# A change to a kernel

A Trainium2 kernel in raw Bass. Each change is traced through the code before it is run; then its result is given, and at the end why.

## The inputs

From the reference program:

~~~python
kernel_name = 'mk_cond_resid_d2_seqx_r8_9a8d7d'
~~~

The reference program's inputs, by name, type and shape:

~~~text
x: float32 [128, 32, 256]
itok_Bx257_0_4111: int32 [128, 257]
itok_B_37_3939: int32 [128]
itok_B_0_7: int32 [128]
fside_8xS_0: float32 [8, 32]
L0_cond_Wq: float32 [256, 256]
L0_cond_Wk: float32 [128, 256]
L0_cond_Wv: float32 [128, 256]
L0_cond_Wo: float32 [256, 256]
L0_cond_q_norm_scale: float32 [32]
L0_cond_k_norm_scale: float32 [32]
L0_cond_k_blocks: float32 [4112, 4, 16, 32]
L0_cond_v_blocks: float32 [4112, 4, 16, 32]
L1_cond_weights: float32 [8, 32, 32]
~~~

## The kernel

This version passes the check below. Parts that the changes do not touch are left out, as marked.

~~~python
from contextlib import ExitStack
import concourse.bass as bass
from concourse import mybir
ALU = mybir.AluOpType
ACT = mybir.ActivationFunctionType
AX = mybir.AxisListType.X
F32 = mybir.dt.float32
BF16 = mybir.dt.bfloat16
I32 = mybir.dt.int32
I16 = mybir.dt.int16
P = 128
B, T, D = 128, 32, 256
G, M, HD = 4, 2, 32
HALF = HD // 2
GH = G * HD
BLOCK = 16
NBLK = 257
CBLK = 16 * NBLK
WINDOW = 128
TILES = B * T // P
SEEN_AT = 7
BT = P // T
ROW = 2 * GH
PAIR = 2
NR = 80
WIN = PAIR * NR
NSUB = 8
NW = 3
JW = WINDOW // BLOCK + 3
RB = BLOCK // PAIR
RING = 8
LAG = 1
GT = 4
NGRP = TILES // GT
SCALE = float(D) ** -0.5
EPS = 1e-6
BIG = 2.0 ** 100
MISS = 131072.0
MAGIC = 12582912.0
INV2PI = 0.15915494309189535
TWO_PI = (6.28125, 0.00193500518798828125, 3.019915981956753e-07)
HALF_PI = 1.5707963267948966
PI_IN = 3.1415925
CONST_COLS = [("iota", NBLK), ("upos", WIN), ("inv", HALF), ("jwin", JW), ("tcol", 1), ("batch", 1), ("oprow", RB), ("eps", 1),
              ("ident", P), ("dmask", T), ("blk1", P), ("bdm", BT), ("earlier", 5 * P)]
CO = {}
NCONST = 0
for _name, _w in CONST_COLS:
    CO[_name] = (NCONST, NCONST + _w)
    NCONST += _w
def attention_kernel(nc, xT, x, table, p0, p0T, subj, wkvT, wqT, woT, qs, ks, cache, wsub, consts, sel4, out):
    blk_dram = nc.dram_tensor("block_scratch", [B, JW], F32, kind="Internal").ap()
    ws_dram = nc.dram_tensor("subject_scratch", [B, HD * (HD + 1)], F32, kind="Internal").ap()
    merged = nc.dram_tensor("merged_blocks", [B * NW * BLOCK, ROW], F32, kind="Internal").ap()
    mask_dram = nc.dram_tensor("mask_scratch", [TILES, T, BT, WIN], BF16, kind="Internal").ap()
    with ExitStack() as ctx:
        def sb(name, shape, dt=F32):
            return ctx.enter_context(nc.sbuf_tensor(name, shape, dt))
        def sem(name):
            return ctx.enter_context(nc.semaphore(name))
        bank = [ctx.enter_context(nc.psum_tensor(f"bank{i}", [P, 512], F32)) for i in range(8)]
        cst = sb("cst", [P, NCONST])
        sel4_sb = sb("sel4_sb", [BT, P])
        wkv = sb("wkv", [P, 2, 2 * GH])
        wq = sb("wq", [P, 2, 2 * GH])
        wo = sb("wo", [P, M, D])
        qs_sb = sb("qs_sb", [P, HD])
        ks_sb = sb("ks_sb", [P, HD])
        tab_i = sb("tab_i", [P, NBLK], I32)
# ... lines 70 to 112 left out
        minus_sn = ang
        ccss = {w: (sb(f"cc_{w}", [P, TILES, HD]), sb(f"ss_{w}", [P, TILES, HD])) for w in "kq"}
        mask = [sb(f"mask{i}", [P, BT, WIN], BF16) for i in range(2)]
        wsg = sb("wsg", [P, TILES, HD + 1])
        sq = sb("sq", [P, 2, GT * 2 * GH])
        ra = sb("ra", [P, 2, GT * 2 * GH])
        ssum = sb("ssum", [P, 2, GT * 8])
        rms = sb("rms", [P, 2, GT * 8])
        rin = sb("rin", [P, 2, GT * 8])
        nrm_rb = sb("nrm_rb", [P, 2, 2, GT * 2 * GH])
        nrm, rb = nrm_rb[:, 0, :, :], nrm_rb[:, 1, :, :]
        wall = ra[:, :, :].rearrange("p k n -> p (k n)")[:, 0:HD * (HD + 1)]
        qT = sb("qT", [P, TILES, M, P])
        kv_all = sb("kv_all", [P, RING, PAIR, 2, GH])
# ... lines 127 to 140 left out
        xin = [a[:, 0:D] for a in (tab, junk)]
        x1 = [nrm[:, i, 0:D] for i in range(2)]
        ob = [nrm[:, i, D:2 * D] for i in range(2)]
        wbd = [sb(f"wbd{i}", [P, BT, HD]) for i in range(2)]
        def c(name):
            return cst[:, CO[name][0]:CO[name][1]]
        ident = c("ident")
        cst_in = sem("cst_in")
# ... lines 149 to 153 left out
        wrow_in = sem("wrow_in")
        blk_in = [sem(f"blk_in{i}") for i in range(2)]
        blk_out = [sem(f"blk_out{w}") for w in range(NW)]
        subj_in = sem("subj_in")
        ws_got = sem("ws_got")
        ws_stored = sem("ws_stored")
        mask_out = sem("mask_out")
        mask_in = [sem(f"mask_in{i}") for i in range(2)]
# ... lines 162 to 174 left out
        dst_ps = sem("dst_ps")
        sidx_rdy = sem("sidx_rdy")
        bounds_rdy = sem("bounds_rdy")
        mrow_rdy = sem("mrow_rdy")
# ... lines 179 to 181 left out
        sin_done = sem("sin_done")
        rope_rdy = sem("rope_rdy")
        zeroed = sem("zeroed")
        proj_done = sem("proj_done")
        sq_done = sem("sq_done")
        ss_done = sem("ss_done")
        rms_done = sem("rms_done")
        rin_done = sem("rin_done")
        nrm_done = sem("nrm_done")
        vcopy = sem("vcopy")
        ra_done = sem("ra_done")
        rb_done = sem("rb_done")
        rope_done = sem("rope_done")
        qt_ps = sem("qt_ps")
        qt_done = sem("qt_done")
        scat = sem("scat")
        old_in = [sem(f"old_in{i}") for i in range(RING)]
        win_in = [sem(f"win_in{i}") for i in range(RING)]
        gcur_done = sem("gcur_done")
        pool_passed = sem("pool_passed")
        dve_passed = sem("dve_passed")
        kt_ps = sem("kt_ps")
        kt_done = sem("kt_done")
        s_done = sem("s_done")
        sm_done = sem("sm_done")
        exp_done = sem("exp_done")
        pt_ps = sem("pt_ps")
        pt_done = sem("pt_done")
        pv_done = sem("pv_done")
        rinv_done = sem("rinv_done")
        rdiag_done = sem("rdiag_done")
        r_done = sem("r_done")
        rbc_done = sem("rbc_done")
        on_done = sem("on_done")
        wo_done = sem("wo_done")
        x1_done = sem("x1_done")
        l1_done = sem("l1_done")
        ob_done = sem("ob_done")
        qbd_done = sem("qbd_done")
        wbd_done = sem("wbd_done")
        x_in = [sem(f"x_in{i}") for i in range(2)]
        o_out = [sem(f"o_out{i}") for i in range(2)]
        block = ctx.enter_context(nc.Block())
        NB1 = 2 * NGRP
        proj_bank = [(bank[a], bank[a + 1]) for a in (0, 2, 6)]
        def alone(eng, sem_):
            eng.sem_inc(sem_, 1)
        def runs(emit):
            def driver(eng):
                emit(0, True, False)
                with eng.Fori(1, B // 8 - 1) as it:
                    emit(it, False, False)
                emit(B // 8 - 1, False, True)
            return driver
        @block.sync
        def _(sp):
            sp.dma_start(tab_i[:, :], table).then_inc(idx_in, 16)
            sp.dma_start(p0_i[:, 0:1], p0.rearrange("(b o) -> b o", o=1)).then_inc(idx_in, 16)
            sp.dma_start(subj_i[:, :], subj.rearrange("(b o) -> b o", o=1)).then_inc(subj_in, 16)
            sp.dma_start(cst[:, :], consts).then_inc(cst_in, 16)
            def load_xt(grp):
                sp.dma_start(qT[:, grp * GT:(grp + 1) * GT, :, :], xT[:, grp * GT:(grp + 1) * GT, :, :]).then_inc(xt_in[grp], 16)
            load_xt(0)
            load_xt(1)
            sp.wait_ge(blk_rdy, 1)
            sp.dma_start(blk_dram, blkw[:, :]).then_inc(blk_stored, 16)
            sp.wait_ge(blk_stored, 16)
            sp.dma_start(wrow[:, :, :].rearrange("p b j -> p (b j)"),
                         blk_dram.rearrange("b j -> (b j)").partition_broadcast(P)).then_inc(wrow_in, 16)
            load_xt(2)
            sp.wait_ge(ws_got, 16)
            sp.dma_start(ws_dram, wall).then_inc(ws_stored, 16)
            sp.wait_ge(ws_stored, 16)
            for q in range(BT):
                sp.dma_start(wsg[q * HD:(q + 1) * HD, :, :],
                             ws_dram.rearrange("(i q) (c e) -> q c i e", q=BT, c=HD)[q]).then_inc(ws_in, 16)
            sp.wait_ge(blk_in[1], 16)
            load_xt(3)
            sp.wait_ge(blk_out[0], 16)
            load_xt(4)
            sp.wait_ge(blk_out[2], 16)
            for grp in range(5, NGRP):
                load_xt(grp)
            sp.wait_ge(mask_out, 16 * BT)
            def load_mask(tile, k):
                for g in range(G):
                    sp.dma_start(mask[k][g * T:(g + 1) * T, :, :].rearrange("t q w -> t (q w)"),
                                 mask_dram[bass.ds(tile, 1), :, :, :].rearrange("i t q w -> (i t) (q w)"))\
                        .then_inc(mask_in[k], 16)
            def load_x(tile, k):
                sp.dma_start(xin[k][:, :], x[bass.ts(tile, P), :]).then_inc(x_in[k], 16)
            def step(it, first, last_):
                for k in range(2):
                    tile = it * 2 + k
                    if not last_:
                        sp.wait_ge(sm_done, tile * 4 + 4)
                        load_mask(tile + 2, k)
                        sp.wait_ge(x1_done, tile + 1)
                        load_x(tile + 2, k)
                    sp.wait_ge(ob_done, tile + 1)
                    sp.dma_start(out[bass.ts(tile, P), :], ob[k][:, :]).then_inc(o_out[k], 16)
            for k in range(2):
                load_mask(k, k)
                load_x(k, k)
            runs(step)(sp)
            for k in range(2):
                sp.wait_ge(o_out[k], 16 * (TILES // 2))
        @block.gpsimd
        def _(pool):
            pool.wait_ge(subj_in, 16)
            pool.indirect_dma_start(wall, None, wsub, bass.IndirectOffsetOnAxis(ap=subj_i[:, :], axis=0),
                                    bounds_check=NSUB - 1, oob_is_err=False).then_inc(ws_got, 16)
            for i in range(2):
                pool.memset(qbd[i][:, :, :, :], 0.0).then_inc(zeroed, 1)
                pool.wait_ge(zeroed, 2 * i + 1)
                pool.memset(pT[i][64:P, :, :, :], 0.0).then_inc(zeroed, 1)
                pool.wait_ge(zeroed, 2 * i + 2)
            pool.memset(kv_all[64:P, :, :, :, :], 0.0).then_inc(zeroed, 1)
            pool.wait_ge(zeroed, 5)
            def fetch_blocks(i, w):
                pool.indirect_dma_start(blk_st[i], None, cache.rearrange("(r a) c -> r (a c)", a=BLOCK),
                                        bass.IndirectOffsetOnAxis(ap=blk_i[:, w:w + 1], axis=0),
                                        bounds_check=CBLK - 1, oob_is_err=False).then_inc(blk_in[i], 16)
            def store_blocks(i, w):
                pool.wait_ge(blk_in[i], 16)
                pool.dma_start(merged.rearrange("(b w o) c -> b w (o c)", w=NW, o=BLOCK)[:, w, :], blk_st[i])\
                    .then_inc(blk_out[w], 16)
            pool.wait_ge(blk_rdy, 1)
            fetch_blocks(0, 0)
            pool.wait_ge(wrow_in, 16)
            fetch_blocks(1, 2)
            store_blocks(0, 0)
            def tables(w, sc_):
                cc, ss = ccss[w]
                lo_b, hi_b = (sc_[:, h * HALF:(h + 1) * HALF].rearrange("p (o d) -> p o d", o=1)
                              .broadcast_to([P, TILES, HALF]) for h in range(2))
                pool.tensor_tensor(cc[:, :, 0:HALF], cs[:, :, :], lo_b, ALU.mult)
                pool.tensor_tensor(cc[:, :, HALF:HD], cs[:, :, :], hi_b, ALU.mult)
                pool.tensor_tensor(ss[:, :, 0:HALF], minus_sn[:, :, :], hi_b, ALU.mult)
                pool.tensor_tensor(ss[:, :, HALF:HD], sn[:, :, :], lo_b, ALU.mult).then_inc(rope_rdy, 1)
            pool.wait_ge(scales_rdy, 1)
            pool.wait_ge(sin_done, 3)
            tables("k", ks_sb)
            store_blocks(1, 2)
            store_blocks(1, 1)
            tables("q", qs_sb)
            def scatter(i):
                pool.indirect_dma_start(merged, bass.IndirectOffsetOnAxis(ap=sidx[:, i:i + 1], axis=0), kvn[:, i, :], None,
                                        bounds_check=B * NW * BLOCK - 1, oob_is_err=False).then_inc(scat, 16)
            def rope_a(grp, k, w, heads, cnt):
                pool.wait_ge(nrm_done, cnt + 1)
                n = GT * heads * HD
                a = nrm[:, k, 0:n].rearrange("p (t h d) -> p t h d", t=GT, h=heads)
                cc = ccss[w][0][:, bass.ts(grp, GT), :].rearrange("p t (o d) -> p t o d", o=1).broadcast_to([P, GT, heads, HD])
                pool.tensor_tensor(ra[:, k, 0:n].rearrange("p (t h d) -> p t h d", t=GT, h=heads), a, cc, ALU.mult)\
                    .then_inc(ra_done, 1)
            pool.wait_ge(rope_rdy, 2)
            pool.wait_ge(ws_stored, 16)
            sent = 0
            for grp in range(2 * NGRP):
                if grp >= 2:
                    pool.wait_ge(rope_done, grp - 1)
                if grp < NGRP:
                    rope_a(grp, grp % 2, "k", G, grp)
                else:
                    rope_a(grp - NGRP, grp % 2, "q", 2 * G, grp)
                if grp == 2:
                    for w in range(NW):
                        pool.wait_ge(blk_out[w], 16)
                    pool.wait_ge(sidx_rdy, 1)
                goal = 2 * (grp - 2) if 2 < grp <= NGRP else 12 + (5 * (grp - NGRP) + 1) // 2 if grp > NGRP else 0
                for i in range(sent, min(TILES, goal)):
                    if i % GT == 0:
                        pool.wait_ge(rope_done, i // GT + 1)
                        pool.wait_ge(vcopy, 2 * (i // GT) + 2)
                    scatter(i)
                sent = max(sent, goal)
            for i in range(sent, TILES):
                scatter(i)
            def gather_old(index, k):
                pool.indirect_dma_start(kv[k][0:NR, :, :, :].rearrange("p a b c -> p (a b c)"), None,
                                        cache.rearrange("(r a) c -> r (a c)", a=PAIR),
                                        bass.IndirectOffsetOnAxis(ap=index, axis=0),
                                        bounds_check=CBLK * RB - 1, oob_is_err=False).then_inc(old_in[k], 16)
            def gather_new(index, k):
                pool.indirect_dma_start(kv[k][0:NR, :, :, :].rearrange("p a b c -> p (a b c)"), None,
                                        merged.rearrange("(r a) c -> r (a c)", a=PAIR),
                                        bass.IndirectOffsetOnAxis(ap=index, axis=0),
                                        bounds_check=B * NW * RB - 1, oob_is_err=False).then_inc(win_in[k], 16)
            pool.wait_ge(gidx_rdy, 1)
            pool.wait_ge(zeroed, 5)
            for n in range(4):
                gather_old(gidx[:, 0, n:n + 1], n)
            pool.wait_ge(scat, 16 * TILES)
            for n in range(RING - LAG):
                pool.wait_ge(old_in[n], 16)
                gather_new(gidx[:, 1, n:n + 1], n)
                if n + 4 < RING:
                    gather_old(gidx[:, 0, n + 4:n + 5], n + 4)
            def step(it, first, last_):
                for k in range(2):
                    tile = it * 2 + k
                    if not last_:
                        pool.wait_ge(gcur_done, tile + 1)
                    for j in range(4):
                        if not last_:
                            pool.wait_ge(pv_done, tile * 4 + (j + 1))
                            alone(pool, pool_passed)
                            gather_old(gcur[k][:, 0, j:j + 1], 4 * k + j)
                        if last_ and (k == 1 or j >= LAG):
                            continue
                        kn, jn = (k, j - LAG) if j >= LAG else (1 - k, j + 4 - LAG)
                        pool.wait_ge(old_in[4 * kn + jn], 16 * (it + (1 if kn > k else 2)))
                        alone(pool, pool_passed)
                        gather_new(gidx[:, 1, 4 + jn:5 + jn] if first and kn > k else gcur[kn][:, 1, jn:jn + 1], 4 * kn + jn)
            runs(step)(pool)
        @block.scalar
        def _(act):
            act.dma_start(small_i[:, 0, :], p0T).then_inc(small_in, 16)
            act.dma_start(sel4_sb[:, :], sel4).then_inc(small_in, 16)
            act.dma_start(wkv[:, :, :], wkvT.rearrange("(c p) n -> p c n", p=P)).then_inc(w_in, 16)
            act.dma_start(wq[:, :, :], wqT.rearrange("(c p) n -> p c n", p=P)).then_inc(w_in, 16)
            act.dma_start(wo[:, :, :], woT.rearrange("(m p) n -> p m n", p=P)).then_inc(w_in, 16)
            act.dma_start(qs_sb[:, :], qs.partition_broadcast(P)).then_inc(w_in, 16)
            act.dma_start(ks_sb[:, :], ks.partition_broadcast(P)).then_inc(w_in, 16)
            u2 = c("upos").rearrange("p (e n) -> p e n", e=PAIR)
            NLOW = WINDOW // PAIR
            def masks(tiles):
                for i in tiles:
                    nc.scalar.activation(mrow[:, i, :, 0:NLOW], u2[:, :, 0:NLOW], ACT.Relu, bias=lo[:, i:i + 1], scale=-BIG)
                    nc.scalar.activation(mrow[:, i, :, NLOW:NR], u2[:, :, NLOW:NR], ACT.Relu, bias=hi[:, i:i + 1], scale=BIG)\
                        .then_inc(mrow_rdy, 1)
            def store_masks():
                act.wait_ge(mrow_rdy, TILES)
                for q in range(BT):
                    act.dma_start(mask_dram[:, :, q, :].rearrange("i t w -> t i w"),
                                  mrow[q * T:(q + 1) * T, :, :, :].rearrange("p i e n -> p i (e n)")).then_inc(mask_out, 16)
# ... lines 419 to 426 left out
            def root(grp_cnt, k, n):
                act.wait_ge(ss_done, grp_cnt + 1)
                nc.scalar.activation(rms[:, k, 0:n], ssum[:, k, 0:n], ACT.Sqrt, bias=c("eps"), scale=1.0 / HD)\
                    .then_inc(rms_done, 1)
            def squares(cnt):
                k = cnt % 2
                for h in range(2):
# ... lines 434 to 440 left out
                    if cnt == NGRP // 2 and h == 0:
                        act.wait_ge(blk_out[1], 16)
                        act.wait_ge(blk_out[2], 16)
                    if cnt < NGRP:
                        nc.scalar.activation(sq[:, k, h * 2 * GH:(h + 1) * 2 * GH].rearrange("p (t n) -> p t n", t=2),
                                             src[:, :, 0:GH], ACT.Square).then_inc(sq_done, 1)
                        nc.scalar.activation(kvn[:, slice(cnt * GT + 2 * h, cnt * GT + 2 * h + 2), GH:ROW], src[:, :, GH:2 * GH], ACT.Copy)\
                            .then_inc(vcopy, 1)
                    else:
                        nc.scalar.activation(sq[:, k, h * 4 * GH:(h + 1) * 4 * GH], ps[:, :], ACT.Square)\
                            .then_inc(sq_done, 1)
            def evac(grp):
                for h in range(2):
                    act.wait_ge(qt_ps, 2 * grp + h + 1)
                    nc.scalar.activation(qT[:, slice(grp * GT + 2 * h, grp * GT + 2 * h + 2), :, :].rearrange("p t m q -> p (t m q)"),
                                         bank[4 + h][:, :], ACT.Copy).then_inc(qt_done, 1)
# ... lines 457 to 459 left out
            for cnt in range(2 * NGRP):
# ... lines 461 to 464 left out
                elif cnt == 6:
                    store_masks()
                root(cnt, cnt % 2, GT * G if cnt < NGRP else GT * 2 * G)
                if cnt >= NGRP + 3:
                    evac(cnt - NGRP - 3)
            for grp in range(NGRP - 3, NGRP):
                evac(grp)
            def kt_evac(m, k):
                act.wait_ge(kt_ps, m + 1)
                nc.scalar.activation(kT[k][:, :, :].rearrange("p b (e n) -> p (b e) n", e=PAIR),
                                     bank[4][:, :].rearrange("p (b n) -> p b n", b=4)[:, :, 0:NR],
                                     ACT.Copy).then_inc(kt_done, 1)
            def make_qbd(tile, k):
                for g in range(G):
                    ins = nc.scalar.activation(qbd[k][g * HD:(g + 1) * HD, :, :, g * T:(g + 1) * T],
                                               qT[g * HD:(g + 1) * HD, bass.ds(tile, 1), :, :].rearrange(
                                                   "p o m (q t) -> p (o q) m t", q=BT), ACT.Copy, scale=-1.0)
                    if g == G - 1:
                        ins.then_inc(qbd_done, 1)
# ... lines 484 to 512 left out
        def _(dve):
            n_chain = [0]
            def link(ins):
                n_chain[0] += 1
                ins.then_inc(chain, 1)
                dve.wait_ge(chain, n_chain[0])
            V = nc.vector
# ... lines 520 to 531 left out
            dve.wait_ge(cst_in, 16)
            link(V.tensor_scalar(slot[:, :], c("jwin"), pra[:, 1:2], 0.0, ALU.add, ALU.max))
            link(V.tensor_scalar(slot[:, :], slot[:, :], float(NBLK - 1), None, ALU.min))
            for j in range(JW):
                link(V.scalar_tensor_tensor(junk[:, :], c("iota"), slot[:, j:j + 1], tab[:, :], ALU.is_equal, ALU.mult,
# ... lines 537 to 545 left out
            V.tensor_scalar(hi[:, :], hi[:, :], 128.0, -BIG, ALU.add, ALU.mult)
            link(V.tensor_tensor(nlo[:, :], nlo[:, :], nlo2[:, :], ALU.min))
            link(V.tensor_scalar(lo[:, :], nlo[:, :], -BIG, None, ALU.mult))
            dve.sem_inc(bounds_rdy, 1)
            pos_b = pos[:, :].rearrange("p (t o) -> p t o", o=1).broadcast_to([P, TILES, HALF])
            inv_b = c("inv").rearrange("p (o d) -> p o d", o=1).broadcast_to([P, TILES, HALF])
            link(V.tensor_tensor(ang[:, :, :], pos_b, inv_b, ALU.mult))
            def reduced(dest, shift):
                link(V.tensor_scalar(kk[:, :, :], ang[:, :, :], INV2PI, shift / (2 * 3.141592653589793), ALU.mult, ALU.add))
                link(V.tensor_scalar(kk[:, :, :], kk[:, :, :], MAGIC, None, ALU.add))
                link(V.tensor_scalar(kk[:, :, :], kk[:, :, :], MAGIC, None, ALU.subtract))
                link(V.scalar_tensor_tensor(dest[:, :, :], kk[:, :, :], -TWO_PI[0], ang[:, :, :], ALU.mult, ALU.add))
                link(V.scalar_tensor_tensor(dest[:, :, :], kk[:, :, :], -TWO_PI[1], dest[:, :, :], ALU.mult, ALU.add))
                link(V.scalar_tensor_tensor(dest[:, :, :], kk[:, :, :], -TWO_PI[2], dest[:, :, :], ALU.mult, ALU.add))
            reduced(red, 0.0)
            link(V.tensor_scalar(red[:, :, :], red[:, :, :], PI_IN, -PI_IN, ALU.min, ALU.max))
            dve.sem_inc(ang_rdy, 1)
            reduced(cs, HALF_PI)
            link(V.tensor_scalar(cs[:, :, :], cs[:, :, :], HALF_PI, PI_IN, ALU.add, ALU.min))
            V.tensor_scalar(kk[:, :, :], cs[:, :, :], -PI_IN, None, ALU.max).then_inc(ang_rdy, 1)
            dve.wait_ge(w_in, 80)
            for sc_ in (qs_sb, ks_sb):
# ... lines 568 to 582 left out
            for w in range(NW):
                ins = V.tensor_scalar(seen[:, w, :, :], wrow[:, :, :].rearrange("p b j -> p j b"),
                                      blkw[:, JW - NW + w:JW - NW + w + 1], None, ALU.is_equal)
            ins.then_inc(seen_rdy, 1)
            dve.wait_ge(lost_ps, 1)
            V.tensor_scalar(final[:, :], bank[5][:, 0:NW * (BLOCK + 1)].rearrange("p (w o) -> p w o", w=NW)[:, :, BLOCK], 0.0,
                            None, ALU.is_equal)
            link(V.tensor_scalar(lost[:, :, :].rearrange("p w o -> p (w o)"), bank[5][:, 0:NW * (BLOCK + 1)], 0.0, MISS,
                                 ALU.is_gt, ALU.mult))
            V.tensor_copy(names[:, :, 0], final[:, :])
            V.tensor_scalar(names[:, :, 1], final[:, :], c("batch"), None, ALU.mult)
            link(V.tensor_tensor(names[:, :, 2], final[:, :], c("iota")[:, 0:NW], ALU.mult))
            dve.sem_inc(names_rdy, 1)
            dve.wait_ge(found_ps, 1)
            link(V.tensor_copy(found[:, :, :].rearrange("p j a -> p (j a)"), bank[4][:, 128:128 + 3 * JW]))
            link(V.scalar_tensor_tensor(entry[:, :], found[:, :, 1], float(NW), found[:, :, 2], ALU.mult, ALU.add))
            V.tensor_scalar(first_row[:, 0, 0:NW], entry[:, JW - NW:JW], float(BLOCK), None, ALU.mult)
            link(V.tensor_tensor(dabs[:, :, :], lost[:, :, 0:BLOCK],
                                 c("iota")[:, 0:BLOCK].rearrange("p (w o) -> p w o", w=1).broadcast_to([P, NW, BLOCK]), ALU.add))
            link(V.tensor_tensor(dabs[:, :, :], dabs[:, :, :],
                                 first_row[:, 0, 0:NW].rearrange("p (w o) -> p w o", o=1).broadcast_to([P, NW, BLOCK]), ALU.add))
            da = dabs[:, :, :].rearrange("p w o -> p (w o)")
            link(V.tensor_scalar(dst_bt[:, :], da[:, 0:T], sel16[:, 0:1], None, ALU.mult))
            for v in range(1, BLOCK):
                ins = V.scalar_tensor_tensor(dst_bt[:, :], da[:, v:v + T], sel16[:, v:v + 1], dst_bt[:, :], ALU.mult, ALU.add)
                if v < BLOCK - 1:
                    link(ins)
            ins.then_inc(dst_rdy, 1)
            def gather_rows():
                V.tensor_scalar(first_row[:, 0, :], found[:, :, 0], MISS, None, ALU.mult)
                link(V.tensor_scalar(first_row[:, 1, :], found[:, :, 0], -MISS, MISS, ALU.mult, ALU.add))
                for s_, at in enumerate((blkw, entry)):
                    ins = V.scalar_tensor_tensor(first_row[:, s_, :], at[:, :], float(RB), first_row[:, s_, :], ALU.mult, ALU.add)
                link(ins)
                o_b = c("oprow").rearrange("p (o r) -> p o r", o=1).broadcast_to([P, JW, RB])
                for s_ in range(2):
                    ins = V.tensor_tensor(rows88[:, s_, :].rearrange("p (j o) -> p j o", j=JW),
                                          first_row[:, s_, :].rearrange("p (j o) -> p j o", o=1).broadcast_to([P, JW, RB]),
                                          o_b, ALU.add)
                link(ins)
                link(V.tensor_scalar(rows[:, :, :], rows88[:, :, 0:NR], sel9[:, 0:1], None, ALU.mult))
                for v in range(1, RB + 1):
                    ins = V.scalar_tensor_tensor(rows[:, :, :], rows88[:, :, v:v + NR], sel9[:, v:v + 1], rows[:, :, :],
                                                 ALU.mult, ALU.add)
                    if v < RB:
                        link(ins)
                ins.then_inc(rows_rdy, 1)
            def sizes(cnt):
                heads = G if cnt < NGRP else 2 * G
                return cnt % 2, "k" if cnt < NGRP else "q", heads, GT * heads * HD
            def sums(cnt):
                k, _, heads, n = sizes(cnt)
                dve.wait_ge(sq_done, 2 * cnt + 2)
                V.tensor_reduce(ssum[:, k, 0:GT * heads], sq[:, k, 0:n].rearrange("p (a d) -> p a d", d=HD), AX, ALU.add)\
                    .then_inc(ss_done, 1)
            def invert(cnt):
                k, _, heads, _ = sizes(cnt)
                dve.wait_ge(rms_done, cnt + 1)
                V.reciprocal(rin[:, k, 0:GT * heads], rms[:, k, 0:GT * heads]).then_inc(rin_done, 1)
            def norm(cnt):
                k, _, heads, n = sizes(cnt)
                dve.wait_ge(rin_done, cnt + 1)
                for h in range(2):
                    src = proj_bank[cnt % 3][h][:, :].rearrange("p (t a d) -> p t a d", t=2, d=HD)[:, :, 0:heads, :]
                    rv = rin[:, k, h * 2 * heads:(h + 1) * 2 * heads].rearrange("p (t a o) -> p t a o", t=2, o=1)\
                        .broadcast_to([P, 2, heads, HD])
                    ins = V.tensor_tensor(nrm[:, k, h * n // 2:(h + 1) * n // 2].rearrange("p (t a d) -> p t a d", t=2, d=HD),
                                          src, rv, ALU.mult)
                ins.then_inc(nrm_done, 1)
            def rope_b(cnt):
                k, w, heads, n = sizes(cnt)
                grp = cnt % NGRP
                if grp == 0:
                    dve.wait_ge(rope_rdy, 1 + cnt // NGRP)
                dve.wait_ge(nrm_done, cnt + 1)
                v4 = nrm[:, k, 0:n].rearrange("p (t a d) -> p t a d", t=GT, d=HD)
                o4 = rb[:, k, 0:n].rearrange("p (t a d) -> p t a d", t=GT, d=HD)
                ss = ccss[w][1][:, grp * GT:(grp + 1) * GT, :].rearrange("p t (o d) -> p t o d", o=1)
                for h in range(2):
                    ins = V.tensor_tensor(o4[:, :, :, h * HALF:(h + 1) * HALF], v4[:, :, :, (1 - h) * HALF:(2 - h) * HALF],
                                          ss[:, :, :, h * HALF:(h + 1) * HALF].broadcast_to([P, GT, heads, HALF]), ALU.mult)
                ins.then_inc(rb_done, 1)
            def roped(cnt):
                k, _, heads, n = sizes(cnt)
                grp = cnt % NGRP
                dve.wait_ge(rb_done, cnt + 1)
                dve.wait_ge(ra_done, cnt + 1)
                if cnt < NGRP:
                    dest = kvn[:, grp * GT:(grp + 1) * GT, 0:GH]
                else:
                    if grp >= 2:
                        dve.wait_ge(qt_ps, 2 * grp - 2)
                    dest = qr[:, k, :, :, :].rearrange("p t m q -> p t (m q)")
                V.tensor_tensor(dest, ra[:, k, 0:n].rearrange("p (t n) -> p t n", t=GT),
                                rb[:, k, 0:n].rearrange("p (t n) -> p t n", t=GT), ALU.add).then_inc(rope_done, 1)
            dve.wait_ge(blk_out[0], 16)
            sums(0)
            for cnt in range(2 * NGRP):
                invert(cnt)
                if cnt + 1 < 2 * NGRP:
                    sums(cnt + 1)
                norm(cnt)
                if cnt >= 1:
                    roped(cnt - 1)
                rope_b(cnt)
                if cnt == 0:
                    dve.wait_ge(dst_ps, 1)
                    V.tensor_copy(sidx[:, :], bank[5][:, 128:128 + TILES]).then_inc(sidx_rdy, 1)
                elif cnt == 4:
                    gather_rows()
                elif cnt == 8:
                    dve.wait_ge(rows_ps, 1)
                    V.tensor_copy(gidx[:, :, :].rearrange("p s b -> p (s b)"), bank[4][0:NR, 0:2 * B]).then_inc(gidx_rdy, 1)
            roped(2 * NGRP - 1)
            def pt_evac(n, k, free):
                dve.wait_ge(pt_ps, n + 1)
                if free is not None:
                    dve.wait_ge(pv_done, free)
                V.tensor_copy(pT[k][0:NR, :, :, :].rearrange("p e m q -> p (e m q)"), bank[2 + k][0:NR, :])\
                    .then_inc(pt_done, 1)
            def diag(tile, k):
                dve.wait_ge(exp_done, tile * 4 + 4)
                V.reciprocal(rinv[:, :], rsum[k][:, :]).then_inc(rinv_done, 1)
                dve.wait_ge(rinv_done, tile + 1)
                V.tensor_tensor(rdiag[:, :, :], c("dmask").rearrange("p (o t) -> p o t", o=1).broadcast_to([P, BT * M, T]),
                                rinv[:, :].rearrange("p (n o) -> p n o", o=1).broadcast_to([P, BT * M, T]), ALU.mult)\
                    .then_inc(rdiag_done, 1)
            def rbc_copy(tile):
                dve.wait_ge(pv_done, tile * 4 + 4)
                dve.wait_ge(r_done, tile + 1)
                V.tensor_copy(rbc[:, :, :].rearrange("p a t -> p (a t)"), bank[5][:, 256:512]).then_inc(rbc_done, 1)
            def normed(tile, k, wait_wo):
                rbc_copy(tile)
                dve.wait_ge(rbc_done, tile + 1)
                if wait_wo:
                    dve.wait_ge(wo_done, tile)
                V.tensor_tensor(oT[:, :, :, :].rearrange("p m b t -> p b m t"),
                                bank[5][:, 0:256].rearrange("p (b m t) -> p b m t", b=BT, m=M),
                                rbc[:, :, :].rearrange("p (b m) t -> p b m t", b=BT), ALU.mult).then_inc(on_done, 1)
            def residual(tile, k, it2):
                dve.wait_ge(wo_done, tile + 1)
                dve.wait_ge(x_in[k], it2)
                V.tensor_tensor(x1[k][:, :], bank[6][:, 0:D], xin[k][:, :], ALU.add).then_inc(x1_done, 1)
            def result(tile, k, stored):
                dve.wait_ge(l1_done, tile + 1)
                if stored is not None:
                    dve.wait_ge(o_out[k], stored)
                V.scalar_tensor_tensor(ob[k][:, :], bank[7][:, 0:D], wsg[:, bass.ds(tile, 1), HD:HD + 1].rearrange("p o d -> p (o d)"),
                                       x1[k][:, :], ALU.add, ALU.add).then_inc(ob_done, 1)
            def step(it, first, last_):
                for j in range(8):
                    n = it * 8 + j
                    b2 = j % 2
# ... lines 736 to 741 left out
                    for m in range(M):
                        ins = V.tensor_tensor_reduce(out=sm[b2][:, m, :], in0=bank[b2][:, m * WIN:(m + 1) * WIN],
                                                     in1=mask[j // 4][:, j % 4, :],
                                                     scale=SCALE, scalar=3.0e38, op0=ALU.add, op1=ALU.min,
                                                     accum_out=nmax[b2][:, m:m + 1])
                    ins.then_inc(sm_done, 1)
                    if j % 4 == 1 and not last_:
                        V.tensor_copy(gcur[j // 4][:, :, :], gidx[:, :, bass.ds(it * 8 + (4 * (j // 4) + RING), 4)])\
                            .then_inc(gcur_done, 1)
                    tl = it * 2 + (j // 4 - 1)
# ... lines 752 to 755 left out
                    if not (first and j == 0):
                        pt_evac(n - 1, (j - 1) % 2, None if first and j <= 2 else n - 2)
                    if not tail or j % 4 == 0:
                        continue
# ... lines 760 to 762 left out
                    elif j % 4 == 2:
                        residual(tl, tk, 16 * (it + 1) if j > 4 else 16 * it)
                    else:
                        result(tl, tk, None if first else (16 * it if j > 4 else 16 * (it - 1)) if not isinstance(it, int)
                               else max(0, 16 * it if j > 4 else 16 * (it - 1)) or None)
            def make_wbd(tile, k, used):
                if used:
                    dve.wait_ge(l1_done, tile - 1)
                w = wsg[:, bass.ds(tile, 1), 0:HD].broadcast_to([P, BT, HD])
                m = c("bdm").rearrange("p (q o) -> p q o", o=1).broadcast_to([P, BT, HD])
                V.tensor_tensor(wbd[k][:, :, :], w, m, ALU.mult).then_inc(wbd_done, 1)
            dve.wait_ge(zeroed, 5)
# ... lines 775 to 788 left out
        def _(pe):
# ... lines 790 to 794 left out
            def project(cnt):
                w = wkv if cnt < NGRP else wq
                pe.wait_ge(xt_in[cnt % NGRP], 16)
                if cnt >= 3:
                    pe.wait_ge(nrm_done, cnt - 2)
                    pe.wait_ge(vcopy, 2 * min(cnt - 2, NGRP))
                    pe.wait_ge(sq_done, 2 * (cnt - 2))
                for h in range(2):
# ... lines 803 to 808 left out
            def q_transposes(grp, k):
                pe.wait_ge(rope_done, NGRP + grp + 1)
                for h in range(2):
                    if grp >= 1:
                        pe.wait_ge(qt_done, 2 * grp - 1 + h)
                    for t2 in range(2):
                        for m in range(M):
                            ins = nc.tensor.transpose(bank[4 + h][:, (t2 * M + m) * P:(t2 * M + m + 1) * P],
                                                      qr[:, k, 2 * h + t2, m, :], ident)
                    ins.then_inc(qt_ps, 1)
# ... lines 819 to 849 left out
            def keys_t(slots, m, landed, free):
                if free is not None:
                    pe.wait_ge(kt_done, free)
                for i, s in enumerate(slots):
                    pe.wait_ge(win_in[s], landed)
                    for e in range(PAIR):
                        ins = nc.tensor.transpose(bank[4][:, (i * PAIR + e) * P:(i * PAIR + e + 1) * P],
                                                  kv[s][:, e, 0, :], ident)
                ins.then_inc(kt_ps, 1)
            def scores(j, n, tile, free):
                pe.wait_ge(kt_done, n_pair(n, j))
                pe.wait_ge(qbd_done, tile + 1)
                if free is not None:
                    pe.wait_ge(sm_done, free)
                for m in range(M):
                    ins = mm(bank[j % 2][:, m * WIN:(m + 1) * WIN], qbd[(j // 4) % 2][:, j % 4, m, :],
                             kT[(j // 2) % 2][:, j % 2, :], start=True, stop=True)
                ins.then_inc(s_done, 1)
            def n_pair(n, j):
                return n_pairs[0] + (j // 2 + 1)
            n_pairs = [0]
            def pv(j, free):
                k = j % 2
                if free is not None:
                    pe.wait_ge(on_done, free)
                for e in range(PAIR):
                    for g in range(G):
                        ins = mm(bank[5][g * HD:(g + 1) * HD, (j % 4) * 64:(j % 4) * 64 + 64],
                                 kv[j][:, e, 1, g * HD:(g + 1) * HD], pT[k][:, e, :, g * T:(g + 1) * T],
                                 start=(e == 0), stop=(e == PAIR - 1))
                ins.then_inc(pv_done, 1)
            def recips(tile, free):
                pe.wait_ge(rdiag_done, tile + 1)
                if free:
                    pe.wait_ge(on_done, tile)
                mm(bank[5][:, 256:512], c("blk1"), rdiag[:, :, :].rearrange("p a t -> p (a t)"),
                   start=True, stop=True).then_inc(r_done, 1)
            def out_proj(tile, free):
                pe.wait_ge(on_done, tile + 1)
                if free:
                    pe.wait_ge(x1_done, tile)
                for m in range(M):
                    ins = mm(bank[6][:, 0:D], oT[:, m, :, :].rearrange("p b t -> p (b t)"), wo[:, m, :],
                             start=(m == 0), stop=(m == M - 1))
                ins.then_inc(wo_done, 1)
            def subject(tile, k, free):
                pe.wait_ge(x1_done, tile + 1)
                pe.wait_ge(wbd_done, tile + 1)
                if free:
                    pe.wait_ge(ob_done, tile)
                mm(bank[7][:, 0:D], wbd[k][:, :, :].rearrange("p a b -> p (a b)"), x1[k][:, :],
                   start=True, stop=True).then_inc(l1_done, 1)
# ... lines 902 to 906 left out
            def step(it, first, last_):
                for j in range(8):
                    n = it * 8 + j
                    if j % 2 == 0 and not (last_ and j == 6):
                        m = it * 4 + (j // 2 + 1)
                        nx = 16 * (it + 1) if j < 6 else 16 * (it + 2)
                        keys_t(((j + 2) % 8, (j + 3) % 8), m, nx, m)
                    if not (last_ and j == 7):
                        n_pairs[0] = it * 4 if j < 7 else it * 4 + 4
                        scores((j + 1) % 8, n + 1, it * 2 + (j + 1) // 4, None if first and j < 1 else n)
                    pe.wait_ge(exp_done, n + 1)
                    if not (first and j < 2):
# ... lines 919 to 929 left out
                    if not (first and j == 0):
                        pe.wait_ge(pt_done, n)
                        pv((j - 1) % 8, tl + 1 if tail and j % 4 == 1 else None)
                    if tail and j % 4 == 1:
                        out_proj(tl, not (first and j == 5))
# ... lines 935 to 943 left out
def host_constants():
# ... lines 945 to 947 left out
    v["iota"] = np.tile(np.arange(NBLK), (P, 1))
    v["upos"] = np.tile((np.arange(PAIR)[:, None] + PAIR * np.arange(NR)[None, :]).ravel(), (P, 1))
    freq = np.float32(1) / np.power(np.float32(10000), np.arange(HALF, dtype=np.float32) / np.float32(HALF))
    v["inv"] = np.tile(freq, (P, 1))
    v["jwin"] = np.tile(np.arange(JW) - WINDOW // BLOCK, (P, 1))
    v["tcol"] = (p % T)[:, None]
    v["batch"] = p[:, None]
    v["oprow"] = np.tile(np.arange(RB), (P, 1))
# ... lines 956 to 962 left out
    sel4 = (np.arange(BT)[:, None] == (p // T)[None, :]).astype(np.float32)
    return np.ascontiguousarray(consts), sel4
def kernel(x, itok_Bx257_0_4111, itok_B_37_3939, itok_B_0_7, fside_8xS_0, L0_cond_Wq, L0_cond_Wk, L0_cond_Wv,
           L0_cond_Wo, L0_cond_q_norm_scale, L0_cond_k_norm_scale, L0_cond_k_blocks, L0_cond_v_blocks,
# ... lines 967 to 988 left out
    for name, v in ins.items():
        v = np.ascontiguousarray(v)
        arrays[f"in_{name}"] = v
        args.append(nc.dram_tensor(f"in_{name}", v.shape, mybir.dt.from_np(v.dtype), kind="ExternalInput").ap())
    out = nc.dram_tensor("out", (B * T, D), F32, kind="ExternalOutput").ap()
    attention_kernel(nc, *args, out)
    r = run(nc, [arrays], core_ids=[0])
    return r.results[0]["out"].reshape(B, T, D)
~~~

## The check

Each version is built for the chip and then run in the instruction-level simulator with its race detector on. The run must end, and the outputs must be finite and agree with the reference within bounds. A version can fail by a data race, a semaphore race, a deadlock, NaN or inf, wrong values, a read of memory that it has not written, or a refusal by the build. The simulator fills memory that was never written with NaN and refuses most reads of bytes that still belong to an earlier tile.

## Change 1, to the kernel above

~~~diff
--- before.py
+++ after.py
@@ -19,6 +19,7 @@
 WINDOW = 128
 TILES = B * T // P
 SEEN_AT = 7
+K_SCATTERS, Q_SCATTERS = 12, 5
 BT = P // T
 ROW = 2 * GH
 PAIR = 2
@@ -226,6 +227,19 @@
         proj_bank = [(bank[a], bank[a + 1]) for a in (0, 2, 6)]
         def alone(eng, sem_):
             eng.sem_inc(sem_, 1)
+        def sizes(cnt):
+            heads = G if cnt < NGRP else 2 * G
+            return cnt % 2, "k" if cnt < NGRP else "q", heads, GT * heads * HD, cnt % NGRP
+        def rope_a(eng, cnt):
+            k, w, heads, n, grp = sizes(cnt)
+            eng.wait_ge(nrm_done, cnt + 1)
+            if cnt >= 2:
+                eng.wait_ge(rope_done, cnt - 1)
+            a = nrm[:, k, 0:n].rearrange("p (t h d) -> p t h d", t=GT, h=heads)
+            cc = ccss[w][0][:, grp * GT:(grp + 1) * GT, :].rearrange("p t (o d) -> p t o d", o=1)\
+                .broadcast_to([P, GT, heads, HD])
+            eng.tensor_tensor(ra[:, k, 0:n].rearrange("p (t h d) -> p t h d", t=GT, h=heads), a, cc, ALU.mult)\
+                .then_inc(ra_done, 1)
         def runs(emit):
             def driver(eng):
                 emit(0, True, False)
@@ -249,18 +263,15 @@
             sp.dma_start(wrow[:, :, :].rearrange("p b j -> p (b j)"),
                          blk_dram.rearrange("b j -> (b j)").partition_broadcast(P)).then_inc(wrow_in, 16)
             load_xt(2)
+            load_xt(3)
             sp.wait_ge(ws_got, 16)
             sp.dma_start(ws_dram, wall).then_inc(ws_stored, 16)
             sp.wait_ge(ws_stored, 16)
             for q in range(BT):
                 sp.dma_start(wsg[q * HD:(q + 1) * HD, :, :],
                              ws_dram.rearrange("(i q) (c e) -> q c i e", q=BT, c=HD)[q]).then_inc(ws_in, 16)
-            sp.wait_ge(blk_in[1], 16)
-            load_xt(3)
             sp.wait_ge(blk_out[0], 16)
-            load_xt(4)
-            sp.wait_ge(blk_out[2], 16)
-            for grp in range(5, NGRP):
+            for grp in range(4, NGRP):
                 load_xt(grp)
             sp.wait_ge(mask_out, 16 * BT)
             def load_mask(tile, k):
@@ -326,37 +337,20 @@
             store_blocks(1, 1)
             tables("q", qs_sb)
             def scatter(i):
+                if i % GT == 0:
+                    pool.wait_ge(rope_done, i // GT + 1)
+                    pool.wait_ge(vcopy, 2 * (i // GT) + 2)
                 pool.indirect_dma_start(merged, bass.IndirectOffsetOnAxis(ap=sidx[:, i:i + 1], axis=0), kvn[:, i, :], None,
                                         bounds_check=B * NW * BLOCK - 1, oob_is_err=False).then_inc(scat, 16)
-            def rope_a(grp, k, w, heads, cnt):
-                pool.wait_ge(nrm_done, cnt + 1)
-                n = GT * heads * HD
-                a = nrm[:, k, 0:n].rearrange("p (t h d) -> p t h d", t=GT, h=heads)
-                cc = ccss[w][0][:, bass.ts(grp, GT), :].rearrange("p t (o d) -> p t o d", o=1).broadcast_to([P, GT, heads, HD])
-                pool.tensor_tensor(ra[:, k, 0:n].rearrange("p (t h d) -> p t h d", t=GT, h=heads), a, cc, ALU.mult)\
-                    .then_inc(ra_done, 1)
-            pool.wait_ge(rope_rdy, 2)
-            pool.wait_ge(ws_stored, 16)
-            sent = 0
-            for grp in range(2 * NGRP):
-                if grp >= 2:
-                    pool.wait_ge(rope_done, grp - 1)
-                if grp < NGRP:
-                    rope_a(grp, grp % 2, "k", G, grp)
-                else:
-                    rope_a(grp - NGRP, grp % 2, "q", 2 * G, grp)
-                if grp == 2:
-                    for w in range(NW):
-                        pool.wait_ge(blk_out[w], 16)
-                    pool.wait_ge(sidx_rdy, 1)
-                goal = 2 * (grp - 2) if 2 < grp <= NGRP else 12 + (5 * (grp - NGRP) + 1) // 2 if grp > NGRP else 0
-                for i in range(sent, min(TILES, goal)):
-                    if i % GT == 0:
-                        pool.wait_ge(rope_done, i // GT + 1)
-                        pool.wait_ge(vcopy, 2 * (i // GT) + 2)
+            for w in range(NW):
+                pool.wait_ge(blk_out[w], 16)
+            pool.wait_ge(sidx_rdy, 1)
+            goals = [K_SCATTERS + Q_SCATTERS * grp // 2 for grp in range(NGRP)]
+            for grp, start in enumerate([0] + goals[:-1]):
+                for i in range(start, min(goals[grp], TILES)):
                     scatter(i)
-                sent = max(sent, goal)
-            for i in range(sent, TILES):
+                rope_a(pool, NGRP + grp)
+            for i in range(goals[-1], TILES):
                 scatter(i)
             def gather_old(index, k):
                 pool.indirect_dma_start(kv[k][0:NR, :, :, :].rearrange("p a b c -> p (a b c)"), None,
@@ -627,20 +621,17 @@
                     if v < RB:
                         link(ins)
                 ins.then_inc(rows_rdy, 1)
-            def sizes(cnt):
-                heads = G if cnt < NGRP else 2 * G
-                return cnt % 2, "k" if cnt < NGRP else "q", heads, GT * heads * HD
             def sums(cnt):
-                k, _, heads, n = sizes(cnt)
+                k, _, heads, n, grp = sizes(cnt)
                 dve.wait_ge(sq_done, 2 * cnt + 2)
                 V.tensor_reduce(ssum[:, k, 0:GT * heads], sq[:, k, 0:n].rearrange("p (a d) -> p a d", d=HD), AX, ALU.add)\
                     .then_inc(ss_done, 1)
             def invert(cnt):
-                k, _, heads, _ = sizes(cnt)
+                k, _, heads, _, _ = sizes(cnt)
                 dve.wait_ge(rms_done, cnt + 1)
                 V.reciprocal(rin[:, k, 0:GT * heads], rms[:, k, 0:GT * heads]).then_inc(rin_done, 1)
             def norm(cnt):
-                k, _, heads, n = sizes(cnt)
+                k, _, heads, n, grp = sizes(cnt)
                 dve.wait_ge(rin_done, cnt + 1)
                 for h in range(2):
                     src = proj_bank[cnt % 3][h][:, :].rearrange("p (t a d) -> p t a d", t=2, d=HD)[:, :, 0:heads, :]
@@ -650,8 +641,7 @@
                                           src, rv, ALU.mult)
                 ins.then_inc(nrm_done, 1)
             def rope_b(cnt):
-                k, w, heads, n = sizes(cnt)
-                grp = cnt % NGRP
+                k, w, heads, n, grp = sizes(cnt)
                 if grp == 0:
                     dve.wait_ge(rope_rdy, 1 + cnt // NGRP)
                 dve.wait_ge(nrm_done, cnt + 1)
@@ -663,8 +653,7 @@
                                           ss[:, :, :, h * HALF:(h + 1) * HALF].broadcast_to([P, GT, heads, HALF]), ALU.mult)
                 ins.then_inc(rb_done, 1)
             def roped(cnt):
-                k, _, heads, n = sizes(cnt)
-                grp = cnt % NGRP
+                k, _, heads, n, grp = sizes(cnt)
                 dve.wait_ge(rb_done, cnt + 1)
                 dve.wait_ge(ra_done, cnt + 1)
                 if cnt < NGRP:
@@ -684,7 +673,11 @@
                 norm(cnt)
                 if cnt >= 1:
                     roped(cnt - 1)
+                if cnt == 0:
+                    dve.wait_ge(ws_stored, 16)
                 rope_b(cnt)
+                if cnt < NGRP:
+                    rope_a(dve, cnt)
                 if cnt == 0:
                     dve.wait_ge(dst_ps, 1)
                     V.tensor_copy(sidx[:, :], bank[5][:, 128:128 + TILES]).then_inc(sidx_rdy, 1)
~~~

### Trace

1. Diff, hunk by hunk.
- `K_SCATTERS, Q_SCATTERS = 12, 5`: two constants.
- `sizes` moves out and returns `grp` as a fifth value. `rope_a(eng, cnt)` becomes shared and touches nrm, cc_k/cc_q, ra, nrm_done, rope_done and ra_done.
- SP: `load_xt(3)` moves forward. The waits on blk_in[1] and blk_out[2] go, and groups 4 to 7 follow blk_out[0]. This touches qT and xt_in.
- Pool: the K half of rope_a goes, along with `pool.wait_ge(rope_rdy, 2)` and `pool.wait_ge(ws_stored, 16)`. The scatter waits move into `scatter`, and the order follows `goals`.
- DVE: the unpackings change, ws_stored is awaited at cnt 0, and `rope_a(dve, cnt)` runs for cnt below 8.

2. Unpacking. `sums`, `norm`, `rope_b` and `roped` take five values, as does `invert`. The arithmetic of k, w, heads, n and grp is unchanged: cnt 0 gives k=0, "k", 4, 512, 0; cnt 8 gives 0, "q", 8, 1024, 0. No shape changes.

3. Do `goals` cover each tile once? 12 + 5*grp//2 gives 12, 14, 17, 19, 22, 24, 27, 29. The starts are 0, 12, 14, 17, 19, 22, 24, 27. The ranges join exactly, and the tail sends 29, 30 and 31. That makes 32 scatters, so `scat` reaches 16*32 as `pool.wait_ge(scat, 16 * TILES)` expects.

4. Scatter inputs. Tiles 0, 4 and 8 wait rope_done 1, 2, 3 and vcopy 2, 4, 6. Tile 12, before rope_a(9), waits rope_done 4. Tile 28, before rope_a(15), waits rope_done 8 and vcopy 16. Tiles inside a group follow the group's first on the same queue. `merged` and sidx are guarded by the three blk_out waits and sidx_rdy ahead of the loop.

5. Can the new order deadlock? scatter(0) needs roped(0), which DVE runs in trip 1 and which needs ra_done 1, now from DVE itself in trip 0. rope_a on Pool with cnt 8 needs nrm_done 9 (norm(8), trip 8) and rope_done 7 (roped(6), trip 7). DVE reaches both with no Q product from Pool. roped(8) in trip 9 then needs ra_done 9. On DVE, `wait_ge(rope_done, cnt - 1)` follows roped(cnt-1), so the count is already cnt. At cnt 15 Pool waits nrm_done 16 and rope_done 14, both of which precede roped(15). No cycle.

6. ws_stored on DVE. SP reaches that store after blk_stored and ws_got, and neither needs DVE past blk_rdy. wall is 1056 elements over ra, all of slot 0 and 32 of slot 1. The DVE wait precedes rope_a(dve, 0). Pool's first write to ra sits behind nrm_done 9, which DVE raises later than that wait. The removed Pool wait is therefore replaced.

7. ra_done now has two incrementing engines. Can Pool's increment stand in for one of DVE's? DVE's eighth increment is in trip 7, norm(8) raises nrm_done 9 in trip 8, and Pool waits for 9. DVE completes in issue order, so the value is 8 before Pool adds the ninth. The count keeps its meaning.

8. Reuse of nrm and ra. norm(cnt) overwrites nrm slot k after roped(cnt-2) has waited ra_done cnt-1, so the reader has finished. ra slot 0 at cnt 8 was last read by roped(6), which gives rope_done 7, and Pool waits for 7. K group cnt 2 writes slot 0 after `rope_a` has waited rope_done 1, which roped(0) raises. These hold.

9. New operand for DVE: cc_k, written by Pool's first two `tables("k")` products, while only the fourth carries `.then_inc(rope_rdy, 1)`. `rope_b(0)` waits rope_rdy 1 ahead of rope_a(dve, 0). By the Trainium skill's GPSIMD Engine Reference, each Q7 core takes instructions in turn and completion needs all eight, so the fourth one's completion covers the first two. A tensor_tensor on two SBUF inputs, all from partition 0, is legal on DVE.

10. qT loads. Could group 3 or groups 5 to 7 share bytes with blk_st[1]? The old code loaded groups 5 to 7 after blk_out[2] only, while `store_blocks(1, 1)` could still be reading blk_st[1]. It also loaded group 3 once that buffer was merely filled. Sharing would have been faulty before, so the waits look like pacing. The allocation lines are left out, and nothing more can be settled.

11. The other removed wait, `pool.wait_ge(rope_rdy, 2)`. `tables("q", qs_sb)` writes cc_q with two Pool tensor_tensors, and the semaphore rises on the last of four. rope_a(pool, 8) reads cc_q on Pool. What orders this read after the write? Pool's waits after the tables are:
- blk_out[0..2], all on DMAs issued before `tables("q")`;
- sidx_rdy, which DVE raises in trip 0 knowing only rope_rdy 1;
- rope_done 1, 2, 3 and vcopy 2, 4, 6 for scatters 0 to 11;
- nrm_done 9 and rope_done 7.

12. Does nrm_done 9 carry it? In trip 8 DVE runs norm(8), roped(7), then rope_b(8), and only rope_b(8) waits `rope_rdy, 1 + 8 // 8` = 2. norm(8) comes earlier, so nrm_done 9 carries only rope_rdy 1. rope_done 7 comes from trip 7. The twelve scatters are issued after the tables, but their `scat` is awaited only after the loop.

13. Previously K rope_a ran on Pool after the explicit wait. Now no semaphore stands between Pool's write of cc_q and its read at cnt 8. From cnt 9 on, nrm_done 10 follows rope_b(8) and covers it.

14. Is program order enough? Core k serves its own 16 partitions in both, so the skill's warning about different cores does not hit this pair, and time separates them widely. Elsewhere this kernel puts a semaphore on each same-engine read after write: `dve.wait_ge(rb_done, cnt + 1)`, `rbc_done`, `rinv_done`, `link`. A detector that takes order from semaphores would see the pair as unordered. The skill does not say that program order publishes Pool writes.

15. Side effect: DVE may now run K groups while Pool still reads cs, sn and ang for `tables("q")`. Whether later writers share those bytes lies in lines left out.

16. Weighing. Counts, scatter coverage, ra reuse and deadlock all close. The one open pair is cc_q at Pool's cnt 8, left without any semaphore by the removed rope_rdy wait. It is met on every schedule if the detector does not trust Pool's own order. Values would probably be right, so the forecast is a reported data race, with a pass as the main alternative.

Verdict before the run: it fails with a data race (chance of passing: 42 in 100).

### Result

The version failed with a data race.

~~~text
RaceCondition: Single-core race (core 0)
READ(cc_q) without proper synchronization with prior op WRITE(cc_q) which is Pool instruction #21, but this READ is only synchronized with Pool instructions through #18.
Prior Instruction I-220 :  PL TensorTensor out=[dt.float32@cc_q_set:[[1024, 128], [32, 32], [1, 16]]] in=[dt.float32@trig_set+2048:[[2560, 128], [1, 512]], dt.float32@qs_sb_set:[[32, 128], [0, 32], [1, 16]]] op=AluOpType.mult 
Current Instruction I-272 :  PL TensorTensor wait:S[rope_done]>=7 out=[dt.float32@ra_set:[[2048, 128], [1, 1024]]] in=[dt.float32@nrm_rb_set:[[4096, 128], [1, 1024]], dt.float32@cc_q_set:[[1024, 128], [32, 4], [0, 8], [1, 32]]] op=AluOpType.mult  update:S[ra_done]++1
~~~

## Trying a fix

Steps 11 to 13 found it: Pool #21 is the first product of `tables("q", qs_sb)`, and I-272, behind `rope_done` 7, is `rope_a(pool, 8)` reading cc_q. Pool again needs its own `rope_rdy` count of 2 before that loop.

~~~diff
--- before.py
+++ after.py
@@ -346,4 +346,5 @@
                 pool.wait_ge(blk_out[w], 16)
             pool.wait_ge(sidx_rdy, 1)
+            pool.wait_ge(rope_rdy, 2)
             goals = [K_SCATTERS + Q_SCATTERS * grp // 2 for grp in range(NGRP)]
             for grp, start in enumerate([0] + goals[:-1]):
~~~

The second `rope_rdy` increment sits on the last of the four Q products, so a count of 2 orders all of cc_q before `rope_a(pool, 8)`. Pool issues both increments before the wait, so no new cycle arises, and K groups stay on DVE. The remaining risk is a hidden fault: the earlier qT loads, or left-out buffers sharing the trig bytes now that DVE starts K groups earlier. A pass is likelier. Chance of passing: 85 in 100.

The patched version passed the check.

The run confirms that one wait on Pool clears the reported race, with K `rope_a` still on DVE; the patched version was not run on a chip. It cures the fault. Standing ahead of the loop, the wait also holds back scatters 0 to 11, which read no Q table; just before the first `rope_a(pool, NGRP + grp)` would do. The moved qT loads passed along with it but were not tested alone.

## Why change 1 failed

The rule, from the message, is that the checker does not count Pool program order by itself as synchronisation between two Pool compute instructions. Before the change `pool.wait_ge(rope_rdy, 2)` gave that order: it stood ahead of every `rope_a`, so it covered the Q tables as well as the K tables.

On a chip harm is unlikely (not run). Both operands cover 128 partitions, so each Q7 core reads only what it wrote itself, and the Trainium skill's GPSIMD Engine Reference asks for a wait when a different core wrote. Here the message is stricter than that page.

The trace in hindsight. Steps 11 to 13 decided it, by listing Pool's waits and finding none that carried the second count.

A slip, in step 10: groups 5 to 7 "after blk_out[2] only". SP had also waited `blk_in[1]` and `blk_out[0]`; the possible overlap with `store_blocks(1, 1)` stands all the same. Step 5 is loose too where it says that the count "is already cnt": `roped(cnt - 1)` has been issued by then, but raises `rope_done` only when it completes. The wait asks only for `cnt - 1`, which DVE's earlier instructions supply, so there is still no cycle.

Steps 10 and 15 rested on left-out allocations. The patched version keeps those loads and the DVE K groups, so neither doubt fails the check. The trace named no second fault.

To carry over. When work moves to another engine and its wait is deleted with it, list what else on the old engine relied on that wait, including reads of that engine's own earlier writes. Then check whether each remaining semaphore is raised before or after the point where its engine learned of those writes.
